# A change to a kernel

A Trainium2 kernel in Tile for eight cores. Each change is traced through the code before it is run; then its result is given, and at the end why.

## The inputs

From the reference program:

~~~python
kernel_name = 'mk_xattn_ffn_d1_seqx_r2_380688'
~~~

The reference program's inputs, by name, type and shape, before any split over the cores:

~~~text
x: bfloat16 [8, 512, 1024]
ctx_512: bfloat16 [8, 512, 256]
L0_ffn_select_weight: bfloat16 [8, 1024, 8]
L0_ffn_select_mean_diff: bfloat16 [8, 1024]
L0_ffn_imp_center: bfloat16 [8]
L0_ffn_imp_slope: bfloat16 [8]
L0_ffn_lora_update: bfloat16 [8, 1024, 8]
L0_ffn_lora_degen: bfloat16 [8, 1024, 8]
L0_ffn_bias_w: bfloat16 [8, 1024]
L0_ffn_debias_w: bfloat16 [8, 1024]
~~~

## The kernel

This version passes the check below.

~~~python
from contextlib import ExitStack
import concourse.bass as bass
from concourse import mybir
from concourse.kernels.custom_comms.operand import get_peer_info
from concourse.libnrt import ArmIdentity
BF = mybir.dt.bfloat16
F32 = mybir.dt.float32
ALU = mybir.AluOpType
ACTF = mybir.ActivationFunctionType
AX = mybir.AxisListType
ET = mybir.EngineType
E = 1024
EPS = 1e-5
SCALE = 1.0 / (32.0 ** 0.5)
KMAX2 = (75.0 / (32.0 * SCALE)) ** 2
NCH = 4
def input_shard_spec():
    s = (("core_a", "core_b", "hbm"), None, None)
    return {"x": s, "ctx_512": s}
def chip(arm):
    base = int(arm) - int(arm) % 8
    by_rank = {a.logical % 8: a.pa for a in (ArmIdentity(base + j, n=512) for j in range(8))}
    return [by_rank[r] for r in range(8)]
def kernel(tc, ins, outs):
    nc = tc.nc
    x, ctx = ins["x"], ins["ctx_512"]
    out = outs[0]
    st = ExitStack()
    const = st.enter_context(tc.sbuf_pool(name="const", bufs=1))
    work = st.enter_context(tc.sbuf_pool(name="work", bufs=3))
    fx = st.enter_context(tc.sbuf_pool(name="fx", bufs=2))
    ptp = st.enter_context(tc.sbuf_pool(name="ptp", bufs=5))
    ps_s = st.enter_context(tc.psum_pool(name="ps_s", bufs=2))
    ps_o = st.enter_context(tc.psum_pool(name="ps_o", bufs=1))
    ps_m = st.enter_context(tc.psum_pool(name="ps_m", bufs=1))
    x_all = const.tile([128, 4, E], BF, name="x_all")
    x_sb = [x_all[:, i, :] for i in range(4)]
    c_sb = const.tile([128, 4, 256], BF, name="c_sb")
    nc.sync.dma_start(out=x_sb[0][:, 0:512], in_=x[0, 0:128, 0:512])
    nc.scalar.dma_start(out=c_sb[:], in_=ctx[0].rearrange("(p c) e -> p c e", p=128))
    nc.sync.dma_start(out=x_sb[0][:, 512:1024], in_=x[0, 0:128, 512:1024])
    for qc in range(1, 4):
        nc.sync.dma_start(out=x_sb[qc], in_=x[0, qc * 128:(qc + 1) * 128, :])
    w_raw = const.tile([128, 8, 4, 16], BF, name="w_raw")
    u_raw = const.tile([128, 8, 4, 16], BF, name="u_raw")
    g_raw = const.tile([128, 8, 4, 16], BF, name="g_raw")
    mdb = const.tile([24, E], BF, name="mdb")
    dgT = const.tile([73, E], BF, name="dgT")
    mdn = const.tile([24, E], BF, name="mdn")
    nc.sync.dma_start(out=mdn[0:8, :], in_=ins["L0_ffn_select_mean_diff"][:, :])
    nc.sync.dma_start(out=mdn[8:16, :], in_=ins["L0_ffn_debias_w"][:, :])
    nc.sync.dma_start(out=mdn[16:24, :], in_=ins["L0_ffn_bias_w"][:, :])
    for t_, nm in ((w_raw, "L0_ffn_select_weight"), (u_raw, "L0_ffn_lora_update"), (g_raw, "L0_ffn_lora_degen")):
        for v in range(4):
            for g in range(2):
                nc.sync.dma_start(
                    out=t_[32 * v:32 * v + 32].rearrange("p n (h g) r -> p (n h) g r", h=2)[:, :, g],
                    in_=ins[nm].ap().rearrange("n (h v g p b) s -> v g p (n h) (b s)", h=2, v=4, g=2, p=32, b=2)[v, g])
    cen_b = const.tile([128, 8], BF, name="cen_b")
    slp_b = const.tile([128, 8], BF, name="slp_b")
    nc.scalar.dma_start(out=cen_b[:], in_=ins["L0_ffn_imp_center"].ap().rearrange("(o n) -> o n", o=1).broadcast_to([128, 8]))
    nc.scalar.dma_start(out=slp_b[:], in_=ins["L0_ffn_imp_slope"].ap().rearrange("(o n) -> o n", o=1).broadcast_to([128, 8]))
    ident = const.tile([128, 128], BF, name="ident")
    nc.gpsimd.memset(ident[:], 1.0)
    nc.gpsimd.affine_select(out=ident[:], in_=ident[:], compare_op=ALU.is_equal, fill=0.0, base=0,
                            pattern=[[-1, 128]], channel_multiplier=1)
    zed = const.tile([128, 512], BF, name="zed")
    nc.vector.memset(zed[:], 0.0)
    kT = const.tile([128, 2, 4, 128], BF, name="kT")
    v_sb = const.tile([128, 4, 8, 33], BF, name="v_sb")
    nc.gpsimd.memset(v_sb[:], 1.0)
    HEAT = 768
    other = [0]
    def transpose(out, in_):
        other[0] += in_.shape[-1] if len(in_.shape) == 2 else 128
        nc.tensor.transpose(out, in_, ident[0:in_.shape[0], 0:in_.shape[0]])
    def matmul(out, n, **kw):
        other[0] += n
        nc.tensor.matmul(out, **kw)
    qT = [const.tile([128, 8, 128], BF, name=f"qT{i}") for i in range(4)]
    mhalf = const.tile([128, 1], F32, name="mhalf")
    nc.gpsimd.memset(mhalf[:], -0.5)
    def rstd(ve):
        rs = work.tile([128, 1], F32, tag="rs", name="rs")
        nc.gpsimd.tensor_tensor(out=rs[:], in0=ve[:], in1=mhalf[:], op=ALU.pow)
        return rs
    def prep_q(c):
        stt = work.tile([128, 2, 6], F32, tag="bst", name="bst")
        for hf in range(2):
            nc.vector.bn_stats(out=stt[:, hf, :], in_=x_sb[c][:, hf * 512:(hf + 1) * 512])
            if c and not hf:
                yield
        mv = work.tile([128, 2], F32, tag="mv", name="mv")
        nc.vector.bn_aggr(out=mv[:], in_=stt[:])
        ve = work.tile([128, 1], F32, tag="ve", name="ve")
        nc.vector.tensor_scalar_add(ve[:], mv[:, 1:2], EPS)
        rs = rstd(ve)
        yield
        q = [None, None]
        def norm(half):
            q[half] = work.tile([128, 4, 4, 32], BF, tag=f"q{half}", name="q")
            nc.vector.tensor_scalar(
                out=q[half][:].rearrange("p g v d -> p v g d"),
                in0=x_sb[c][:, half * 512:(half + 1) * 512].rearrange("p (v g d) -> p v g d", v=4, g=4),
                scalar1=mv[:, 0:1], scalar2=rs[:, 0:1], op0=ALU.subtract, op1=ALU.mult)
        def trans(half):
            pq = ps_m.tile([128, 4, 128], BF, tag="m", name="pq")
            for g in range(4):
                transpose(pq[:, g, :], q[half][:, g].rearrange("p v d -> p (v d)"))
            nc.vector.tensor_copy(qT[c][:, half * 4:half * 4 + 4, :], pq[:])
        norm(0)
        if c == 0:
            yield
        norm(1)
        yield
        if c == 1:
            pq = ps_m.tile([128, 8, 128], BF, tag="m", name="pq")
            for g in range(8):
                transpose(pq[:, g, :], q[g // 4][:, g % 4].rearrange("p v d -> p (v d)"))
            nc.vector.tensor_copy(qT[c][:], pq[:])
            yield
            return
        trans(0)
        yield
        trans(1)
        yield
    pk = [ps_s.tile([128, 4, 128], BF, tag="s", name=f"pk{i}") for i in range(2)]
    def warm(k):
        spot = ps_o.tile([128, 512], F32, tag="o", name="spot")
        for _ in range(k):
            nc.tensor.matmul(spot[:, 0:256], lhsT=zed[:, 0:128], rhs=zed[:, 0:256], start=True, stop=True)
    def prep_k(half):
        for t in range(4):
            nc.tensor.transpose(pk[half][:, t, :], c_sb[:, t, half * 128:(half + 1) * 128], ident[:])
    def copy_k(half, copy):
        copy(kT[:, half], pk[half][:])
    blk4 = const.tile([128, 4], BF, name="blk4")
    ones1 = const.tile([128, 1], BF, name="ones1")
    nc.vector.memset(ones1[:], 1.0)
    ksq = [const.tile([128, 4, 128], BF, name=f"ksq{i}") for i in range(2)]
    unsafe = const.tile([1, 1], mybir.dt.int32, name="unsafe")
    def k_norms():
        nrm = ps_s.tile([128, 2, 4, 4], F32, tag="s", name="nrm")
        for half in range(2):
            for t in range(4):
                nc.tensor.matmul(nrm[:, half, t, :], lhsT=ksq[half][:, t, :], rhs=blk4[:], start=True, stop=True)
        big = work.tile([128, 32], BF, tag="big", name="big")
        nc.vector.tensor_scalar(out=big[:], in0=nrm[:].rearrange("p a b c -> p (a b c)"), scalar1=KMAX2, scalar2=None,
                                op0=ALU.is_gt)
        yield
        cnt = ps_s.tile([1, 32], F32, tag="s", name="cnt")
        nc.tensor.matmul(cnt[:], lhsT=ones1[:], rhs=big[:], start=True, stop=True)
        nc.vector.tensor_reduce(out=unsafe[:], in_=cnt[:], axis=AX.X, op=ALU.max)
        yield
    def exact_attention():
        with tc.For_i(0, 4) as c:
            def xs(c0, w):
                return x_all[:, bass.ds(c, 1), bass.ds(c0, w)].rearrange("p o f -> p (o f)")
            stt = fx.tile([128, 2, 6], F32, tag="bst", name="bst")
            for hf in range(2):
                nc.vector.bn_stats(out=stt[:, hf, :], in_=xs(hf * 512, 512))
            mv = fx.tile([128, 2], F32, tag="mv", name="mv")
            nc.vector.bn_aggr(out=mv[:], in_=stt[:])
            ve = fx.tile([128, 1], F32, tag="ve", name="ve")
            nc.vector.tensor_scalar_add(ve[:], mv[:, 1:2], EPS)
            rs = fx.tile([128, 1], F32, tag="rs", name="rs")
            nc.gpsimd.tensor_tensor(out=rs[:], in0=ve[:], in1=mhalf[:], op=ALU.pow)
            qx = fx.tile([128, 2, 4, 128], BF, tag="qx", name="qx")
            for half in range(2):
                q = fx.tile([128, 4, 4, 32], BF, tag="q", name="q")
                nc.vector.tensor_scalar(
                    out=q[:].rearrange("p g v d -> p v g d"),
                    in0=xs(half * 512, 512).rearrange("p (v g d) -> p v g d", v=4, g=4),
                    scalar1=mv[:, 0:1], scalar2=rs[:, 0:1], op0=ALU.subtract, op1=ALU.mult)
                pq = ps_m.tile([128, 4, 128], BF, tag="m", name="pq")
                for g in range(4):
                    nc.tensor.transpose(pq[:, g, :], q[:, g].rearrange("p v d -> p (v d)"), ident[:])
                nc.vector.tensor_copy(qx[:, half], pq[:])
            with tc.For_i(0, 2) as half:
                ks = fx.tile([128, 512], BF, tag="ks", name="ks")
                nc.vector.tensor_copy(ks[:], kT[:, bass.ds(half, 1)].rearrange("p o c k -> p (o c k)"))
                vs = fx.tile([128, 4, 4, 33], BF, tag="vs", name="vs")
                nc.vector.tensor_copy(vs[:], v_sb[:, :, bass.ds(half * 4, 4), :])
                with tc.For_i(0, 4) as g:
                    qs = fx.tile([128, 128], BF, tag="qs", name="qs")
                    nc.vector.tensor_copy(qs[:], qx[:, bass.ds(half, 1), bass.ds(g, 1)].rearrange("p a b k -> p (a b k)"))
                    for kvl in range(4):
                        b = kvl * 32
                        sx = ps_s.tile([128, 512], F32, tag="s", name="sx")
                        nc.tensor.matmul(sx[:], lhsT=qs[b:b + 32, :], rhs=ks[b:b + 32, :],
                                         start=True, stop=True, tile_position=(b, 0))
                        nm = fx.tile([128, 1], F32, tag="nm", name="nm")
                        nc.vector.tensor_reduce(out=nm[:], in_=sx[:], axis=AX.X, op=ALU.max)
                        nc.vector.tensor_scalar(out=nm[:], in0=nm[:], scalar1=-SCALE, scalar2=None, op0=ALU.mult)
                        px = fx.tile([128, 4, 128], BF, tag="px", name="px")
                        nc.scalar.activation(out=px[:].rearrange("p c k -> p (c k)"), in_=sx[:], func=ACTF.Exp,
                                             scale=SCALE, bias=nm[:, 0:1])
                        pp = ps_m.tile([128, 4, 128], BF, tag="m", name="pp")
                        for t in range(4):
                            nc.tensor.transpose(pp[:, t, :], px[:, t, :], ident[:])
                        pxT = fx.tile([128, 4, 128], BF, tag="pxT", name="pxT")
                        nc.vector.tensor_copy(pxT[:], pp[:])
                        ox = ps_o.tile([128, 33], F32, tag="o", name="ox")
                        for t in range(4):
                            nc.tensor.matmul(ox[:], lhsT=pxT[:, t, :],
                                             rhs=vs[:, t, kvl, :],
                                             start=(t == 0), stop=(t == 3))
                        rx = fx.tile([128, 1], F32, tag="rx", name="rx")
                        nc.vector.reciprocal(rx[:], ox[:, 32:33])
                        xc = xs(half * 512 + g * 32 + kvl * 128, 32)
                        nc.vector.scalar_tensor_tensor(out=xc, in0=ox[:, 0:32], scalar=rx[:, 0:1], in1=xc,
                                                       op0=ALU.mult, op1=ALU.add)
        nc.vector.memset(kT[:], 0.0)
        nc.vector.memset(v_sb[:, :, :, 0:32], 0.0)
    wall = const.tile([128, 8, 8, 17], BF, name="wall")
    cmb = const.tile([128, 8, 17], F32, name="cmb")
    mean1 = const.tile([128, 128], BF, name="mean1")
    nc.gpsimd.memset(mean1[:], 1.0 / E)
    cen_s = const.tile([128, 8], F32, name="cen_s")
    FEAT = dict(h=2, v=4, g=2, p=32, b=2)
    def prep_ffn():
        nc.gpsimd.memset(dgT[64:73, :], 1.0)
        nc.gpsimd.tensor_tensor(out=cen_s[:], in0=cen_b[:], in1=slp_b[:], op=ALU.mult)
        nc.gpsimd.tensor_copy(wall[:, :, :, 0:8].rearrange("p k n s -> p n k s"),
                              w_raw[:].rearrange("p n j (b s) -> p n (j b) s", b=2))
        for hf in range(2):
            nc.vector.tensor_copy(mdb[:, hf * 512:hf * 512 + 512].rearrange("n (g v e) -> n v g e", g=2, v=4),
                                  mdn[:, hf * 512:hf * 512 + 512].rearrange("n (v g e) -> n v g e", g=2, v=4))
        yield
        pm = ps_m.tile([128, 8, 24], BF, tag="m", name="pm")
        mv_ = mdb[:].rearrange("n (j p b) -> n j b p", j=4, b=2)
        for kb in range(8):
            transpose(pm[:, kb, :], mv_[:, kb // 2, kb % 2])
        mdT = const.tile([128, 8, 24], BF, name="mdT")
        nc.vector.tensor_copy(mdT[:], pm[:])
        yield
        nc.gpsimd.tensor_scalar(out=wall[:, :, :, 8], in0=mdT[:, :, 0:8], scalar1=-2.0, scalar2=None, op0=ALU.mult)
        nc.gpsimd.tensor_copy(wall[:, :, :, 9:17].rearrange("p k n s -> p n k s"),
                              u_raw[:].rearrange("p n j (b s) -> p n (j b) s", b=2))
        msk = const.tile([16, 8, 17], F32, name="msk")
        nc.gpsimd.memset(msk[:], -1.0)
        nc.gpsimd.memset(msk[:, :, 8:9], -0.5)
        nc.gpsimd.affine_select(out=msk[:, :, 0:9], in_=msk[:, :, 0:9], compare_op=ALU.is_equal, fill=0.0, base=0,
                                pattern=[[-1, 8], [0, 9]], channel_multiplier=1)
        nc.gpsimd.affine_select(out=msk[:, :, 9:17], in_=msk[:, :, 9:17], compare_op=ALU.is_equal, fill=0.0, base=-8,
                                pattern=[[-1, 8], [0, 8]], channel_multiplier=1)
        ones16 = const.tile([16, 128], F32, name="ones16")
        nc.gpsimd.memset(ones16[:], 1.0)
        yield
        gal = const.tile([128, 8, 8, 9], BF, name="gal")
        nc.gpsimd.tensor_copy(gal[:, :, :, 0:8].rearrange("p k n h -> p n k h"),
                              g_raw[:].rearrange("p n j (b h) -> p n (j b) h", b=2))
        nc.gpsimd.tensor_copy(gal[:, :, :, 8], mdT[:, :, 16:24])
        yield
        wk = [const.tile([128, 4 >> i, 136], F32 if i < 2 else BF, name=f"wk{i}") for i in range(3)]
        wv8 = wall[:].rearrange("p k n s -> p k (n s)")
        for i in range(3):
            a, m = (wv8, 4) if i == 0 else (wk[i - 1], 4 >> i)
            nc.gpsimd.tensor_tensor(out=wk[i][:], in0=a[:, 0:m], in1=a[:, m:2 * m], op=ALU.add)
        pc = ps_m.tile([16, 8, 17], F32, tag="m", name="pc")
        for kb in range(8):
            matmul(pc[:].rearrange("p n s -> p (n s)"), 136, lhsT=mdT[:, kb, 0:16],
                             rhs=wall[:, kb].rearrange("p n s -> p (n s)"), start=(kb == 0), stop=(kb == 7))
            if kb == 3:
                yield
        cm = const.tile([16, 8, 17], F32, name="cm")
        nc.vector.tensor_tensor(out=cm[:], in0=pc[:], in1=msk[:], op=ALU.mult)
        yield
        dv_ = dgT[0:72, :].rearrange("r (h v g p b) -> r h g b v p", **FEAT)
        def degen(hf):
            pd = ps_m.tile([72, 4, 128], BF, tag="m", name="pd")
            for kk in range(4):
                transpose(pd[:, kk, :], gal[:, hf * 4 + kk].rearrange("p n h -> p (n h)"))
            for g in range(2):
                nc.vector.tensor_copy(dv_[:, hf, g], pd[:, g * 2:g * 2 + 2].rearrange("r b (v p) -> r b v p", v=4))
        degen(0)
        yield
        degen(1)
        yield
        pcs = ps_m.tile([128, 136], F32, tag="m", name="pcs")
        nc.tensor.matmul(pcs[:], lhsT=mean1[:], rhs=wk[2][:, 0], start=True, stop=True)
        wm = const.tile([128, 136], BF, name="wm")
        nc.vector.tensor_copy(wm[:], pcs[:])
        for hf in range(2):
            wv = wall[:, hf * 4:hf * 4 + 4].rearrange("p k n s -> p k (n s)")
            nc.gpsimd.tensor_tensor(out=wv, in0=wv, in1=wm[:].unsqueeze(1).broadcast_to([128, 4, 136]),
                                    op=ALU.subtract)
        yield
        pb = ps_m.tile([128, 136], F32, tag="m", name="pb")
        nc.tensor.matmul(pb[:], lhsT=ones16[:], rhs=cm[:].rearrange("p n s -> p (n s)"), start=True, stop=True)
        nc.vector.tensor_copy(cmb[:].rearrange("p n s -> p (n s)"), pb[:])
        yield
    prio = const.tile([128, 8], F32, name="prio")
    nc.gpsimd.iota(prio[:], pattern=[[-1, 8]], base=8, channel_multiplier=0, allow_small_or_imprecise_dtypes=True)
    prn = [const.tile([128, 8, 18], F32, name=f"prn{ci}") for ci in range(NCH)]
    for ci in range(NCH):
        nc.vector.memset(prn[ci][:, :, 17:18], 1.0)
    x2 = [const.tile([128, E], BF, name=f"x2_{ci}") for ci in range(NCH)]
    xT = [const.tile([128, 8, 128], BF, name=f"xT{ci}") for ci in range(NCH)]
    PIECES = [[(0, E)], [(0, E)], [(0, 512), (512, 512)], [(c0, 256) for c0 in range(0, E, 256)]]
    SEM0 = [0, 1, 2, 4]
    gat = [[const.tile([128, 8, w], BF, name=f"gat{ci}_{c0}") for c0, w in PIECES[ci]] for ci in range(NCH)]
    bst2 = [const.tile([128, 4, 6], F32, name=f"bst2_{ci}") for ci in range(NCH)]
    class Round:
        def __init__(self, ci, half, gp, left):
            self.ci, self.half, self.gp, self.left, self.po = ci, half, gp, left, None
            self.closing = half == 1 and gp == 1
    def heads():
        for ci in range(NCH):
            for half in range(2):
                for gp in range(2):
                    r = Round(ci, half, gp, 8)
                    for gi in range(2):
                        for kvl in range(4):
                            yield ci, r, half, gp * 2 + gi, kvl
    def qk_exp(hs):
        sc = ps_s.tile([128, 3, 4, 128], F32, tag="s", name="sc")
        fill, other[0] = HEAT - other[0], 0
        if fill < 128:
            other[0] = min(-fill, 384)
        for f0 in range(0, fill if fill >= 128 else 0, 512):
            w = min(fill - f0, 512)
            nc.tensor.matmul(sc[:, f0 // 512].rearrange("p t k -> p (t k)")[:, 0:w], lhsT=zed[:, 0:128],
                             rhs=zed[:, 0:w], start=True, stop=True)
        for t in range(4):
            for i, (ci, r, half, g, kvl) in enumerate(hs):
                b = kvl * 32
                nc.tensor.matmul(sc[:, i, t], lhsT=kT[b:b + 32, half, t, :],
                                 rhs=qT[ci][b:b + 32, half * 4 + g], start=True, stop=True, tile_position=(b, 0))
        pt = ptp.tile([128, 3, 4, 128], BF, tag="pt", name="pt")
        n = len(hs)
        nc.scalar.activation(out=pt[:, 0:n].rearrange("p a b c -> p (a b c)"),
                             in_=sc[:, 0:n].rearrange("p a b c -> p (a b c)"), func=ACTF.Exp, scale=SCALE)
        while pre:
            pre.pop(0)()
        return pt
    def fv(r):
        j = r.half * 2 + r.gp
        return x2[r.ci][:, j * 256:j * 256 + 256]
    def natural(ap, c0, w):
        v0, h0 = c0 % 512 // 128, c0 // 512
        return ap.rearrange("p (h g v e) -> p h v g e", h=2, g=2, v=4)[:, h0, v0:v0 + w // 128]
    def pv(hd, pt):
        ci, r, half, g, kvl = hd
        if r.po is None:
            r.po = ps_o.tile([128, 8, 33], F32, tag="o", name="po")
        for t in range(4):
            nc.tensor.matmul(r.po[:, kvl * 2 + g % 2, :], lhsT=pt[:, t, :],
                             rhs=v_sb[:, t, half * 4 + kvl, :], start=(t == 0), stop=(t == 3))
        r.left -= 1
        if r.left:
            return
        rc = work.tile([128, 8], F32, tag="rc", name="rc")
        nc.vector.reciprocal(rc[:], r.po[:, :, 32])
        on = work.tile([128, 8, 32], F32, tag="on", name="on")
        nc.vector.tensor_tensor(out=on[:], in0=r.po[:, :, 0:32],
                                in1=rc[:].unsqueeze(2).broadcast_to([128, 8, 32]), op=ALU.mult)
        eng = nc.vector if r.closing else nc.gpsimd
        eng.tensor_tensor(out=fv(r).rearrange("p (k e) -> p k e", k=4),
                          in0=x_sb[ci][:, half * 512:half * 512 + 512].rearrange("p (k g e) -> p k g e", k=4, g=2)[:, :, r.gp],
                          in1=on[:].rearrange("p (k g) d -> p k (g d)", g=2), op=ALU.add)
    def stats(r):
        nc.vector.bn_stats(out=bst2[r.ci][:, r.half * 2 + r.gp, :], in_=fv(r))
    def turn(*rr):
        n = 2 * len(rr)
        ptr = pst([128, n, 128], BF, "ptr")
        for i in range(n):
            xv = fv(rr[i // 2]).rearrange("t (p b) -> t b p", b=2)
            transpose(ptr[:, i, :], xv[:, i % 2])
        j = (rr[0].half * 2 + rr[0].gp) * 2
        if tail[0]:
            yield
        nc.vector.tensor_copy(xT[rr[0].ci][:, j:j + n], ptr[:])
        yield
    tail = [False]
    spare = [False]
    pre = []
    turns = [0]
    def pst(shape, dt, name):
        turns[0] += spare[0]
        if turns[0] % 3:
            return ps_s.tile(shape, dt, tag="s", name=name)
        return ps_m.tile(shape, dt, tag="m", name=name)
    def ffn(ci, cc):
        mv = work.tile([128, 2], F32, tag="mv2", name="mv2")
        nc.vector.bn_aggr(out=mv[:], in_=bst2[ci][:])
        ve = work.tile([128, 1], F32, tag="ve2", name="ve2")
        nc.vector.tensor_scalar_add(ve[:], mv[:, 1:2], EPS)
        rs = rstd(ve)
        if tail[0]:
            yield
        sm = work.tile([128, 3], F32, tag="sm", name="sm")
        nc.gpsimd.tensor_scalar(out=sm[:, 0:1], in0=rs[:], scalar1=-1.0, scalar2=None, op0=ALU.mult)
        nc.gpsimd.tensor_scalar(out=sm[:, 1:2], in0=rs[:], scalar1=1.0, scalar2=None, op0=ALU.add)
        nc.gpsimd.tensor_tensor(out=sm[:, 2:3], in0=rs[:], in1=mv[:, 0:1], op=ALU.mult)
        hh = work.tile([128, 1], F32, tag="hh", name="hh")
        nc.vector.reciprocal(hh[:], ve[:])
        nc.vector.tensor_scalar(out=hh[:], in0=hh[:], scalar1=-E * EPS, scalar2=float(E), op0=ALU.mult, op1=ALU.add)
        yield
        pr = pst([128, 8, 17], F32, "pr")
        for kb in range(8):
            matmul(pr[:].rearrange("p n s -> p (n s)"), 136, lhsT=xT[ci][:, kb],
                             rhs=wall[:, kb].rearrange("p n s -> p (n s)"), start=(kb == 0), stop=(kb == 7))
            if kb == 3 and not tail[0]:
                yield
        df = work.tile([128, 8, 8], F32, tag="df", name="df")
        den = work.tile([128, 8], F32, tag="den", name="den")
        num = work.tile([128, 8], F32, tag="num", name="num")
        nc.vector.scalar_tensor_tensor(out=prn[ci][:, :, 0:17], in0=pr[:], scalar=rs[:, 0:1], in1=cmb[:],
                                       op0=ALU.mult, op1=ALU.add)
        nc.vector.tensor_scalar_add(den[:], prn[ci][:, :, 8], hh[:, 0:1])
        nc.vector.tensor_tensor(out=df[:], in0=prn[ci][:, :, 0:8], in1=prn[ci][:, :, 0:8], op=ALU.mult)
        nc.vector.reciprocal(den[:], den[:])
        nc.vector.tensor_reduce(out=num[:], in_=df[:], axis=AX.X, op=ALU.add)
        nc.vector.tensor_tensor(out=den[:], in0=den[:], in1=slp_b[:], op=ALU.mult)
        nc.vector.tensor_tensor(out=num[:], in0=num[:], in1=den[:], op=ALU.mult)
        nc.vector.tensor_tensor(out=num[:], in0=num[:], in1=cen_s[:], op=ALU.subtract)
        ez = work.tile([128, 8], F32, tag="ez", name="ez")
        def expz():
            nc.scalar.activation(out=ez[:], in_=num[:], func=ACTF.Exp, scale=-1.0)
        if tail[0]:
            expz()
        else:
            pre.append(expz)
        yield
        dd = work.tile([128, 8], F32, tag="dd", name="dd")
        nc.vector.tensor_scalar_add(dd[:], ez[:], 1.0)
        dm = work.tile([128, 1], F32, tag="dm", name="dm")
        nc.vector.tensor_reduce(out=dm[:], in_=dd[:], axis=AX.X, op=ALU.min)
        oh = work.tile([128, 8], F32, tag="oh", name="oh")
        nc.vector.scalar_tensor_tensor(out=oh[:], in0=dd[:], scalar=dm[:, 0:1], in1=prio[:],
                                       op0=ALU.is_equal, op1=ALU.mult)
        gm = work.tile([128, 1], F32, tag="gm", name="gm")
        nc.vector.reciprocal(gm[:], dm[:])
        cm = work.tile([128, 1], F32, tag="cm", name="cm")
        nc.vector.tensor_reduce(out=cm[:], in_=oh[:], axis=AX.X, op=ALU.max)
        z = work.tile([128, 73], BF, tag="z", name="z")
        nc.vector.tensor_scalar(out=z[:, 72:73], in0=gm[:], scalar1=-1.0, scalar2=sm[:, 2:3], op0=ALU.add, op1=ALU.mult)
        nc.vector.tensor_scalar(out=oh[:], in0=oh[:], scalar1=cm[:, 0:1], scalar2=gm[:, 0:1],
                                op0=ALU.is_equal, op1=ALU.mult)
        nc.vector.tensor_tensor(out=z[:, 0:72].rearrange("p (n s) -> p n s", s=9), in0=prn[ci][:, :, 9:18],
                                in1=oh[:].unsqueeze(2).broadcast_to([128, 8, 9]), op=ALU.mult)
        x_scale = work.tile([128, 1], F32, tag="xsc", name="x_scale")
        nc.vector.tensor_scalar(out=x_scale[:], in0=gm[:], scalar1=sm[:, 0:1], scalar2=sm[:, 1:2], op0=ALU.mult, op1=ALU.add)
        if ci == NCH - 1:
            xs = work.tile([128, 256], F32, tag="xs", name="xs")
            nc.vector.tensor_scalar(out=xs[:].rearrange("p (v g e) -> p v g e", g=2, e=64), in0=natural(x2[ci][:], 0, 256),
                                    scalar1=x_scale[:, 0:1], scalar2=None, op0=ALU.mult)
        yield
        pz = pst([73, 128], BF, "pz")
        transpose(pz[:], z[:])
        zT = work.tile([73, 128], BF, tag="zT", name="zT")
        nc.vector.tensor_copy(zT[:], pz[:])
        yield
        for pi, (c0, w) in enumerate(PIECES[ci]):
            y = gat[ci][pi]
            for c1 in range(0, w, 512):
                w1 = min(w, 512)
                cs = c0 + c1
                pf = pst([128, w1], F32, "pf")
                matmul(pf[:], w1 // 2, lhsT=zT[:], rhs=dgT[:, cs:cs + w1], start=True, stop=True)
                if ci == NCH - 1 and pi == 0:
                    nc.vector.tensor_tensor(out=y[:, 0, :], in0=pf[:], in1=xs[:], op=ALU.add)
                    continue
                yv = y[:, 0, c1:c1 + w1].rearrange("p (v g e) -> p v g e", g=2, e=64)
                pv_ = pf[:].rearrange("p (v g e) -> p v g e", g=2, e=64)
                for g in range(2):
                    nc.vector.scalar_tensor_tensor(out=yv[:, :, g], in0=natural(x2[ci][:], cs, w1)[:, :, g],
                                                   scalar=x_scale[:, 0:1], in1=pv_[:, :, g], op0=ALU.mult, op1=ALU.add)
                if c1 + 512 < w:
                    yield
            sem = cc.sems[SEM0[ci] + pi]
            for arm in tc.SwitchCoreId([ET.Pool], n=256):
                rank = arm.logical % 8
                pas = chip(arm)
                if rank == 0:
                    cc.wait_entry_barrier(synchronizes=[y[:, 1:8, :]])
                    cc.wait_inc(sem, sum(get_peer_info(pas[r], pas[0]).peer_dma_mask.bit_count()
                                         for r in range(1, 8)), acquire=[y[:, 1:8, :]])
                else:
                    p = get_peer_info(arm.pa, pas[0])
                    cc.remote_dma(y[:, rank, :], y[:, 0, :], remote_sem=sem, pid=p.peer_pid,
                                  routing_id=p.peer_routing_id, dma_engine_mask=p.peer_dma_mask)
            if ci < NCH - 1:
                for arm in tc.SwitchCoreId([ET.SP], n=256):
                    if arm.logical % 8 == 0:
                        nc.sync.dma_start(out=out[:, ci * 128:ci * 128 + 128, c0:c0 + w].rearrange("r t f -> t r f"),
                                          in_=y[:])
            yield
        if ci == NCH - 1:
            for arm in tc.SwitchCoreId([ET.SP], n=256):
                if arm.logical % 8 == 0:
                    for pi, (c0, w) in enumerate(PIECES[ci]):
                        nc.sync.dma_start(out=out[0, ci * 128:ci * 128 + 128, c0:c0 + w], in_=gat[ci][pi][:, 0, :])
                    for pi, (c0, w) in enumerate(PIECES[ci]):
                        nc.sync.dma_start(
                            out=out[1:8, ci * 128:ci * 128 + 128, c0:c0 + w].rearrange("r t f -> t r f"),
                            in_=gat[ci][pi][:, 1:8, :])
    with tc.collective(replica_groups=[list(range(8))], shared_outs=[g[:, 1:8, :] for gs in gat for g in gs],
                       sems=8) as cc:
        A, B, C = 0, 1, 2
        sched = {}
        def plan(gen, k0, *when):
            for dk, slot in when:
                sched.setdefault((k0 + dk, slot), []).append(gen)
        def run(k, slot):
            for gen in sched.pop((k, slot), []):
                next(gen, None)
        man = tc.manual_schedule(engines={ET.PE, ET.Activation, ET.DVE, ET.Pool})
        man.__enter__()
        pq0 = prep_q(0)
        next(pq0)
        nc.vector.tensor_reduce(out=blk4[:], in_=ident[:].rearrange("p (k d) -> p k d", d=32), axis=AX.X, op=ALU.max)
        warm(13)
        prep_k(0)
        prep_k(1)
        warm(4)
        for hf in range(2):
            nc.scalar.activation(out=ksq[hf][:], in_=pk[hf][:], func=ACTF.Square)
        copy_k(1, nc.scalar.copy)
        copy_k(0, nc.vector.tensor_copy)
        nc.gpsimd.tensor_copy(v_sb[:, :, :, 0:32], c_sb[:].rearrange("p c (k d) -> p c k d", d=32))
        kn = k_norms()
        next(pq0)
        next(kn)
        warm(4)
        next(pq0)
        next(kn)
        next(pq0)
        warm(3)
        flag = nc.values_load(unsafe[0:1, 0:1], min_val=0, max_val=128)
        with tc.If(flag > 0, preferred_fallthrough_block=False):
            exact_attention()
        plan(pq0, 1, (0, C))
        plan(prep_q(1), 0, (1, B), (1, C), (2, C), (3, C))
        plan(prep_ffn(), 0, (1, B), (2, C), (3, B), (3, C), (4, B), (4, C), (5, C), (6, C), (7, B), (8, B))
        plan(prep_q(2), 8, (-4, C), (-3, B), (2, C), (4, B), (8, B))
        plan(prep_q(3), 16, (-1, B), (1, C), (2, C), (4, B), (8, B))
        hs = list(heads())
        todo = []
        pts = []
        def after(h):
            nonlocal first, last_turn
            k, slot = (h + 1) // 4 + 1 - (h % 4 == 3), B if h % 4 == 1 else C
            r = hs[h][1] if h >= 0 else None
            if slot == C:
                if r is not None and r.left == 0:
                    j = r.half * 2 + r.gp
                    if h == len(hs) - 1:
                        last_turn = turn(r)
                        next(last_turn)
                    elif j == 0:
                        first = r
                    elif j == 1:
                        plan(turn(first, r), k + 1, (2, C) if r.ci == 0 else (0, C))
                    elif j == 2:
                        first = r
                        if r.ci == NCH - 1:
                            plan(turn(r), k + 1, (0, C))
                    else:
                        plan(turn(first, r), k + 1, (0, B))
                    if r.closing:
                        stats(r)
                    else:
                        todo.append((k + 1, r))
                if k and k % 8 == 0 and k < 32:
                    plan(ffn(k // 8 - 1, cc), k, (1, B), (2, B), (3, B), (4, C), (6, B),
                         (6, C), (7, B) if k == 24 else (7, C), (8, C), (8, C))
            run(k, slot)
            if slot == C:
                while todo and todo[0][0] <= k:
                    stats(todo.pop(0)[1])
        first = last_turn = None
        done = 0
        tiles = [hs[i:i + 3] for i in range(0, len(hs), 3)]
        for i in range(len(tiles) + 1):
            if i < len(tiles):
                pts.append(qk_exp(tiles[i]))
                spare[0] = i == len(tiles) - 1
            if i == 0:
                run(0, B)
                run(0, C)
                warm(5)
                continue
            if i == 1:
                warm(2)
            n = 0
            while done < (3 * i - 3 if i < len(tiles) else len(hs)) and n < (4 if i < len(tiles) else 16):
                tail[0] = done >= len(hs) - 4
                pv(hs[done], pts[done // 3][:, done % 3])
                if done % 2:
                    after(done)
                done += 1
                n += 1
                if done % 8 == 0 and i < len(tiles):
                    break
        for key in sorted(sched):
            run(*key)
        end = ffn(NCH - 1, cc)
        next(end)
        next(last_turn)
        for _ in end:
            pass
        man.__exit__(None, None, None)
    st.close()
~~~

## The check

Each version is built for the chip and then run in the instruction-level simulator with its race detector on. The run must end, and the outputs must be finite and agree with the reference within bounds. A version can fail by a data race, a semaphore race, a deadlock, NaN or inf, wrong values, a read of memory that it has not written, or a refusal by the build. The simulator fills memory that was never written with NaN and refuses most reads of bytes that still belong to an earlier tile. Tile gives a tile its slot at its first write; tiles of one tag take their slots in the order in which the code first writes them, while other ready work may be reordered; a deadlock over slots is found when the kernel is built.

## Change 1, to the kernel above

~~~diff
--- before.py
+++ after.py
@@ -72,8 +72,8 @@
     HEAT = 768
     other = [0]
     def transpose(out, in_):
-        other[0] += in_.shape[-1] if len(in_.shape) == 2 else 128
-        nc.tensor.transpose(out, in_, ident[0:in_.shape[0], 0:in_.shape[0]])
+        other[0] += in_.shape[0]
+        nc.tensor.transpose(out, in_, ident[:])
     def matmul(out, n, **kw):
         other[0] += n
         nc.tensor.matmul(out, **kw)
@@ -230,7 +230,7 @@
         pm = ps_m.tile([128, 8, 24], BF, tag="m", name="pm")
         mv_ = mdb[:].rearrange("n (j p b) -> n j b p", j=4, b=2)
         for kb in range(8):
-            transpose(pm[:, kb, :], mv_[:, kb // 2, kb % 2])
+            nc.tensor.transpose(pm[:, kb, :], mv_[:, kb // 2, kb % 2], ident[0:24, 0:24])
         mdT = const.tile([128, 8, 24], BF, name="mdT")
         nc.vector.tensor_copy(mdT[:], pm[:])
         yield
@@ -316,8 +316,6 @@
     def qk_exp(hs):
         sc = ps_s.tile([128, 3, 4, 128], F32, tag="s", name="sc")
         fill, other[0] = HEAT - other[0], 0
-        if fill < 128:
-            other[0] = min(-fill, 384)
         for f0 in range(0, fill if fill >= 128 else 0, 512):
             w = min(fill - f0, 512)
             nc.tensor.matmul(sc[:, f0 // 512].rearrange("p t k -> p (t k)")[:, 0:w], lhsT=zed[:, 0:128],
@@ -532,7 +530,7 @@
         with tc.If(flag > 0, preferred_fallthrough_block=False):
             exact_attention()
         plan(pq0, 1, (0, C))
-        plan(prep_q(1), 0, (1, B), (1, C), (2, C), (3, C))
+        plan(prep_q(1), 0, (1, B), (1, C), (2, C), (4, B))
         plan(prep_ffn(), 0, (1, B), (2, C), (3, B), (3, C), (4, B), (4, C), (5, C), (6, C), (7, B), (8, B))
         plan(prep_q(2), 8, (-4, C), (-3, B), (2, C), (4, B), (8, B))
         plan(prep_q(3), 16, (-1, B), (1, C), (2, C), (4, B), (8, B))
~~~

### Trace

1. The diff, hunk by hunk.
 - `transpose` helper: the counter adds `in_.shape[0]`, and the identity becomes `ident[:]`, [128,128].
 - `prep_ffn`: the eight `pm` transposes call `nc.tensor.transpose` directly with `ident[0:24, 0:24]`. PSUM tag "m" is touched; the counter no longer sees them.
 - `qk_exp`: the carry `other[0] = min(-fill, 384)` goes, so only the filler widths in `sc` (tag "s") change.
 - Plan of `prep_q(1)`: its fourth trip moves from (3,C) to (4,B). That affects a tag "m" tile, `qT[1]` and the q0/q1 slots.

2. Helper: does any remaining caller pass fewer than 128 partitions against a 128-wide identity? `trans` and the c==1 branch pass `q[...]` as [128, 128]. `degen` passes `gal[:, hf * 4 + kk]` as [128, 72], output `pd[:, kk, :]` [72,128]. `turn` passes 128 tokens by 128 strided columns. `ffn` passes `z[:]`, [128,73], output [73,128]. Each old slice was `ident[0:128, 0:128]`, the same bytes. The only short caller was `mv_`, with 24 partitions, and it now names `ident[0:24, 0:24]`, exactly what the old helper formed. Output `pm[:, kb, :]` is [128,24]. The operands agree everywhere.

3. Filler: can a changed count write outside `sc`, or leave something unread? `other[0]` is now never negative, so fill is at most 768: pieces w=512 into `sc[:, 0]` and w=256 into `sc[:, 1]`. Each `sc[:, i]` is 4x128 fp32, one 2 KiB bank. With the carry, fill could reach 895, still two banks. `zed` is 512 wide, enough. Every QK matmul that follows has start=True and overwrites its own columns; each finishes its group alone, so cleared written-bits elsewhere in the bank harm nothing. The last tile holds two heads (128 = 42x3+2) and the exp reads `sc[:, 0:2]`, both fully written. For the first tile, `trans(0)` counts 512, leaving fill=256. All of this alters PE load and no value.

4. The moved trip: what does it contain? For c=1, trip 1 ends after the first `bn_stats`, trip 2 after `rstd`, trip 3 after both norms, and trip 4 does eight transposes into `pq` and the copy to `qT[1]`. Four plan entries remain, so the copy still runs.

5. Is `qT[1]` written before its first reader? Slot (k,B) is h=4k-3 and (k,C) is h=4k-1, so (3,C) is h=11 and (4,B) is h=13. Running `done`: i=2 ends at 3, i=3 at 6, i=4 stops at 8 by the break, i=5 reaches 12 by n=4, i=6 reaches 15. The old trip fell in i=5 and the new in i=6. Heads 32 and up use ci=1; head 32 is the last of `tiles[10]` (30,31,32), issued at i=10. The write comes four tiles earlier, and Tile orders that PE read after the DVE copy.

6. Tag "m" has bufs=1; could the moved `pq` fall inside another open tile? `prep_ffn` trips are: 1 (1,B), 2 (2,C) `pm`, 3 (3,B), 4 (3,C) `gal`, 5 (4,B) `pc` kb 0 to 3 and a yield, 6 (4,C) kb 4 to 7 and `cm`. So `pc` stays open from (4,B) to (4,C), the very slot chosen. A `pq` first written between these halves would wait in the PE stream for `pc` to be released, while the rest of `pc` stood behind it.

7. The order inside (4,B) decides. `plan` appends, and `run` goes through the list in order. `plan(prep_q(1), ...)` stands before `plan(prep_ffn(), ...)`, so the list is [prep_q(1), prep_ffn]. PE gets eight `pq` transposes, then `pc` kb 0 to 3; DVE gets the `qT[1]` copy, which depends only on those transposes. `pc` then takes the freed slot. The cycle does not form.

8. Other "m" users before (4,C): `prep_q(2)` at (4,C) does only a `bn_stats`; the first `turn` is planned from h=15, k=4, at k+1+2, that is (7,C). `pm` was copied at (2,C), and `pq0`'s last tile at (1,C). None straddles.

9. Longer-lived q tiles: `work` has three slots per tag, and the next q0/q1 writer after `prep_q(1)` is `prep_q(2)` at (10,C). Its `mv`, `rs` and `bst` tiles are finished at the norms. No slot shortage arises.

10. Forecast: no fault was found. The riskiest access is `pq` in slot (4,B) beside the split `pc`; the plan order, with `prep_q(1)` appended first, closes it. The version is expected to end with correct values.

Verdict before the run: it passes the check (chance of passing: 95 in 100).

### Result

The version passed the check.

## Why change 1 passed

A near version deadlocked:

~~~text
concourse.bass_interp.DeadlockException: Deadlock detected!
Tile pq_747 (needed by I-748, InstMatmult from kernel.py::76) is waiting for a slot of tag 'm' of pool 'ps_m' (bufs=1); all of that tag's slots are held by pc_713.
If the tiles on a line above must be live at the same time, raise bufs= for their tag or give some of them another tag.
Core 0, ins I-749, InstMatmult from kernel.py::76 deadlocked waiting for instruction I-748, InstMatmult from kernel.py::76 to start in instruction I-749
Core 0, ins I-750, InstMatmult from kernel.py::76 deadlocked waiting for instruction I-749, InstMatmult from kernel.py::76 to start in instruction I-750
~~~

From that version to this one:

~~~diff
--- before.py
+++ after.py
@@ -531,5 +531,5 @@
             exact_attention()
         plan(pq0, 1, (0, C))
-        plan(prep_q(1), 0, (1, B), (1, C), (2, C), (4, C))
+        plan(prep_q(1), 0, (1, B), (1, C), (2, C), (4, B))
         plan(prep_ffn(), 0, (1, B), (2, C), (3, B), (3, C), (4, B), (4, C), (5, C), (6, C), (7, B), (8, B))
         plan(prep_q(2), 8, (-4, C), (-3, B), (2, C), (4, B), (8, B))
~~~

`ps_m` has `bufs=1`, and `pc` holds the only slot of tag "m" across a yield: trip 5 of `prep_ffn`, in (4,B), does kb 0 to 3, and trip 6, in (4,C), does kb 4 to 7 and the `cm` read.

The near version ran the last trip of `prep_q(1)` in (4,C). Its plan line precedes that of `prep_ffn`, and `run` keeps append order, so the eight `pq` transposes stood before the remaining `pc` matmuls on PE. `pq_747` waited for the slot held by `pc_713`, whose release lay behind it. The message names both tiles; the order inside the slot is read from the code.

Here `(4, B)` puts `pq` ahead of the first `pc` matmul, by the same append order. `pq` needs only PE transposes and the DVE copy to `qT[1]`, after which the slot is free for `pc`. The rule, from the message and the Tile facts given with the check, is that tiles of one tag take slots in written order, here under a manual PE order.

`qT[1]` is still in time: (4,B) is h=13, reached at i=6, and its first reader, head 32, is in `tiles[10]`.

The other hunks are harmless: `mv_` keeps a 24-wide identity, all other inputs have 128 partitions, and filler stays within two banks of `sc`.

On a chip. No chip run of this version is shown, and a pass in the simulator leaves that open.

The trace in hindsight. The forecast was right. Steps 6 and 7 decided it: step 6 found `pc` open from (4,B) to (4,C), and step 7 used the append order to place `pq` before `pc`. The near version's message confirms step 6's statement that a `pq` written between the two halves would wait for `pc`. The pass settles the open point on slots at the build, and those on `qT[1]` being ready and on the changed filler in the simulator only. No step rested on left-out lines.

To carry over. When a generator's trip moves in a manual schedule, check whether another generator holds the only slot of its tag across a yield, and in which order the plan calls place the two within the shared slot.
